# A change to a kernel

A Trainium2 kernel in raw Bass. Each change is traced through the code before it is run; then its result is given, and at the end why.

## The inputs

From the reference program:

~~~python
kernel_name = 'mk_conv_preact_d2_conv_nchw128_67c502'
_drawn_inputs = setup_inputs
def setup_inputs(seed: int = 0):
    np.random.seed(seed)
    _w = jnp.asarray
    def _rec_inputs():
        import jax
        import jax.numpy as jnp
        _gk = jax.random.key(seed)
        x = -0.000125 + 0.9999 * jax.random.normal(jax.random.fold_in(_gk, 1), (16, 128, 128, 128), jnp.float32)
        return x
    x = _rec_inputs()
    def _L0_conv_setup():
        import jax, jax.numpy as jnp
        import numpy as np
        key = jax.random.key(seed)
        k1, k2 = jax.random.split(key)
        x = jax.random.normal(k1, (16, 128, 128, 128), dtype=jnp.float32)
        weight = jax.random.normal(k2, (128, 128, 3, 3), dtype=jnp.float32)
        return {'x': x, 'weight': weight}
    _L0_conv_all = _L0_conv_setup()
    _L0_conv_in = {k: v for k, v in _L0_conv_all.items() if k in ('weight', )}
    del _L0_conv_all
    def _L1_conv_setup():
        import jax, jax.numpy as jnp
        import numpy as np
        key = jax.random.key(seed)
        k1, k2 = jax.random.split(key)
        z_e = jax.random.normal(k1, (32, 128, 64, 64), dtype=jnp.float32)
        embedding = jax.random.normal(k2, (512, 128), dtype=jnp.float32)
        return {'z_e': z_e, 'embedding': embedding}
    _L1_conv_all = _L1_conv_setup()
    _L1_conv_in = {k: v for k, v in _L1_conv_all.items() if k in ('embedding', )}
    del _L1_conv_all
    return {
        "x": x,
        "L0_conv_weight": _L0_conv_in["weight"],
        "L1_conv_embedding": _L1_conv_in["embedding"],
    }
def setup_inputs(seed=0):
    import zlib
    import numpy as np
    out = dict(_drawn_inputs(seed))
    spreads = {}
    factors = {}
    for name, (base, spread) in spreads.items():
        noise = np.random.default_rng([zlib.crc32(name.encode()), seed]).standard_normal(out[name].shape)
        drawn = base * np.exp(spread * noise) if base else spread * noise
        out[name] = jnp.asarray(drawn.astype(out[name].dtype))
    for name, factor in factors.items():
        out[name] = (out[name] * factor).astype(out[name].dtype)
    return out
~~~

## The kernel

This version passes the check below. Lines that stand in the diff are not repeated here, as marked.

~~~python
from contextlib import ExitStack
import numpy as np
import concourse.bass as bass
from concourse import mybir
F32 = mybir.dt.float32
F16 = mybir.dt.float16
I32 = mybir.dt.int32
U32 = mybir.dt.uint32
ALU = mybir.AluOpType
ACT = mybir.ActivationFunctionType
AX = mybir.AxisListType
P = 128
IMGS, H, W = 16, 128, 128
# ... lines 14 to 19 stand in the diff
CPI = H // ROWS
PPI = CPI // 2
PAIRS = IMGS * PPI
HALO = 2
# ... lines 24 to 34 stand in the diff
def constants():
    c = np.zeros((P, C_ALL), np.float32)
    c[:, C_ID:C_ID + P] = np.eye(P)
    c[:, C_GRP:C_GRP + P] = np.kron(np.eye(P // GROUP), np.full((GROUP, GROUP), 1.0 / GROUP))
    c[:, C_CODE:C_CODE + BLOCKS] = np.arange(P)[:, None] + P * np.arange(BLOCKS)[None, :]
    return c
def walk(eng, pair, gn):
    def span(lo, hi, on):
# ... lines 43 to 80 stand in the diff
def program(nc, x, weight, embedding, const, out):
    ctx = ExitStack()
    with ctx:
        def sb(name, shape, dt=F32):
            return ctx.enter_context(nc.sbuf_tensor(name, shape, dt))
        def pb(name, shape, dt=F32):
# ... lines 87 to 101 stand in the diff
        best = [sb(f"best{k}", [P, 8]) for k in range(2)]
# ... lines 103 to 146 stand in the diff
        score_done = sem("score_done")
        best_done = sem("best_done")
        place_done = sem("place_done")
        idx_done = sem("idx_done")
        idx_spread = sem("idx_spread")
        row_done = sem("row_done")
        onehot_done = sem("onehot_done")
        code_done = sem("code_done")
        out_done = sem("out_done")
        gn_dve = sem("gn_dve")
        gn_pe = sem("gn_pe")
        gn_act = sem("gn_act")
        gn_ready = [None, sem("gn_ready1"), sem("gn_ready2")]
        in_const, in_w, in_e = sem("in_const"), sem("in_w"), sem("in_e")
# ... lines 161 to 171 stand in the diff
            return 2 * m - 1 if k == 1 else 2 * m + 2
# ... lines 173 to 179 stand in the diff
        def _(sp):
            sp.dma_start(cst[:, :], const).then_inc(in_const, 16)
            sp.dma_start(w_nat.rearrange("p a b -> p (a b)"),
                         weight.rearrange("o c i j -> o (c i j)")).then_inc(in_w, 16)
            sp.dma_start(e_nat, embedding.rearrange("(b k) c -> k b c", k=P)).then_inc(in_e, 16)
            def load(p, h):
                if not (isinstance(p, int) and p == 0):
                    sp.wait_ge(loaded[h], 16 * p)
                sp.dma_start(slot(p, h), xv[:, p // PPI, p % PPI, h, :]).then_inc(loaded[h], 16)
            def store(p, h):
                sp.wait_ge(out_done, 2 * p + h + 1)
                sp.dma_start(ov[:, p // PPI, p % PPI, h, :], slot(p, h)).then_inc(stored[h], 16)
# ... lines 192 to 198 stand in the diff
                            sp.wait_ge(stored[h], 16 * (t + L_LOAD - RING + 1))
                        load(t + L_LOAD, h)
                    if f"out{h}" in on:
                        store(t - L_VQ if h else t - L_VQ - 1, 1 - h)
            walk_loads(sp, pair, lambda: sp.wait_ge(su_dve, SU_DONE))
            for h in range(2):
# ... lines 205 to 316 stand in the diff
                    nc.tensor.transpose(ps_t16[n % 2], src[:, tap, :],
                                        id16[:, :]).then_inc(su_pe, 1)
                    n += 1
            for b in range(BLOCKS):
                for part in range(2):
                    pe.wait_ge(su_dve, SU_SPLIT + n - 1)
                    nc.tensor.transpose(ps_t16[n % 2], eR[:, part, b, :],
                                        id16[:, :]).then_inc(su_pe, 1)
                    n += 1
            for b in range(BLOCKS):
                mm = nc.tensor.matmul(ps_score[0][:, b * P:(b + 1) * P], ones, diag[:, b, :],
# ... lines 328 to 350 stand in the diff
                                pe.wait_ge(zv_done, v + 1)
                            if not (isinstance(t, int) and TILES * v + q < 2):
                                pe.wait_ge(best_done, TILES * v + q - 1)
                            tile = slice(q * P, (q + 1) * P)
                            ps = ps_score[q % 2][:, :]
                            nc.tensor.matmul(ps, zv[h][:, 0, tile], eT[:, 0, :], start=True, stop=False)
                            nc.tensor.matmul(ps, zv[h][:, 0, tile], eT[:, 1, :], start=False, stop=False)
# ... lines 358 to 378 stand in the diff
                                mm = nc.tensor.matmul(ps_idx[:, r * P:(r + 1) * P],
# ... lines 380 to 393 stand in the diff
            walk(pe, pair, gn)
        @block.vector
        def _(dve):
            v = nc.vector
            steps = [0]
            def link(ins):
                steps[0] += 1
                ins.then_inc(su_dve, 1)
                dve.wait_ge(su_dve, steps[0])
            dve.wait_ge(in_w, 16)
            link(v.tensor_reduce(small[:, 4:5], w_nat.rearrange("p a b -> p (a b)"), AX.X, ALU.max,
                                 apply_absolute_value=True))
            dve.wait_ge(in_e, 16)
            link(v.tensor_reduce(small[:, 5:6], e_nat.rearrange("p a b -> p (a b)"), AX.X, ALU.max,
                                 apply_absolute_value=True))
            link(v.tensor_copy(small[:, 8:9], small[:, 5:6]))
            assert steps[0] == SU_EMAX
            dve.wait_ge(su_pool, 1)
            link(v.tensor_copy(small[:, 5:6], small[:, 9:10]))
            link(v.tensor_scalar(small[:, 4:6], small[:, 4:6], 2.0 ** -100, 2.0 ** 100, ALU.max, ALU.min))
            link(v.tensor_scalar(small[:, 10:12].bitcast(I32), small[:, 4:6].bitcast(I32), 0x7F800000,
                                 None, ALU.bitwise_and))
# ... lines 416 to 426 stand in the diff
            link(v.tensor_tensor(e_nat, e_sc, e_sc, ALU.mult))
            link(v.tensor_reduce(small[:, 12:16], e_nat, AX.X, ALU.add))
            dve.wait_ge(in_const, 16)
            for b in range(BLOCKS):
                link(v.tensor_scalar(diag[:, b, :], cst[:, C_ID:C_ID + P], small[:, 12 + b:13 + b],
                                     None, ALU.mult))
            link(v.memset(ones, 1.0))
            link(v.memset(best[0][:, :], 3.0e38))
            link(v.memset(best[1][:, :], 3.0e38))
# ... lines 436 to 442 stand in the diff
                                  ).then_inc(su_dve, 1)
                    n += 1
            for b in range(BLOCKS):
                for part in range(2):
                    dve.wait_ge(su_pe, n + 1)
                    v.tensor_copy(eT[:, part, b * P:(b + 1) * P], ps_t16[n % 2]
                                  ).then_inc(su_dve, 1)
                    n += 1
            dve.wait_ge(su_pe, n + 1)
# ... lines 452 to 491 stand in the diff
                        if "vq" not in on:
                            return
                        hold(dve, score_done, TILES * c + q + 1)
                        if not (isinstance(t, int) and TILES * c + q < 2):
                            hold(dve, place_done, TILES * c + q - 1)
                        v.tensor_tensor_reduce(scores[q % 2][:, :], ps_score[q % 2][:, :],
                                               code_bias[:, :], 1.0, -3.0e38, ALU.add, ALU.max,
                                               best[q % 2][:, 0:1]).then_inc(best_done, 1)
                    def find(q):
                        if "vq" not in on:
                            return
# ... lines 503 to 536 stand in the diff
                        hold(dve, code_done, w + 1)
                        y = slot(t - L_VQ if h else t - L_VQ - 1, 1 - h)
                        v.scalar_tensor_tensor(y, ps_code[:, :], code_scale, y,
                                               ALU.mult, ALU.add).then_inc(out_done, 1)
                    find(3)
                    if "vq" in on:
                        hold(dve, place_done, TILES * (c + 1))
                        if not (isinstance(t, int) and c < 2):
                            hold(dve, idx_spread, c - 1)
# ... lines 546 to 553 stand in the diff
    setup_over()
# ... lines 555 to 563 stand in the diff
    pair(PAIRS + L_VQ, {"out0"})
def kernel(x, L0_conv_weight, L1_conv_embedding):
    import concourse.bacc as bacc
    from concourse.bass_utils import run_bass_kernel_spmd
    nc = bacc.Bacc("TRN2", target_bir_lowering=False, num_devices=1)
    arrays, args = {}, []
    for name, a in (("x", x), ("weight", L0_conv_weight), ("embedding", L1_conv_embedding),
                    ("const", constants())):
        a = np.ascontiguousarray(a)
        arrays[f"in_{name}"] = a
        args.append(nc.dram_tensor(f"in_{name}", a.shape, mybir.dt.from_np(a.dtype),
                                   kind="ExternalInput").ap())
    args.append(nc.dram_tensor("out_0", x.shape, F32, kind="ExternalOutput").ap())
    program(nc, *args)
    r = run_bass_kernel_spmd(nc, [arrays], core_ids=[0])
    return r.results[0]["out_0"]
~~~

## The check

Each version is built for the chip and then run in the instruction-level simulator with its race detector on. The run must end, and the outputs must be finite and agree with the reference within bounds. A version can fail by a data race, a semaphore race, a deadlock, NaN or inf, wrong values, a read of memory that it has not written, or a refusal by the build. The simulator fills memory that was never written with NaN and refuses most reads of bytes that still belong to an earlier tile.

## Change 1, to the kernel above

~~~diff
--- before.py
+++ after.py
@@ -14,6 +14,10 @@
 CODES = 512
 BLOCKS = CODES // P
 TAPS = 9
+SEGS = 4
+KW = 3
+PROW = 2
+COUPLES = 2 * PROW
 ROWS = 4
 CH = ROWS * W
 TILES = CH // P
@@ -24,11 +28,11 @@
 GROUP = 4
 EPS = 1e-5
 L_STAT = PPI + 1
-L_LOAD = L_STAT + 2
+L_LOAD = L_STAT + 1
 L_VQZ = PPI + 1
 L_VQ = L_VQZ + 1
-RING = L_LOAD + L_VQ + 3
-ZS = 128.0
+RING = L_LOAD + L_VQ + 2
+ZS = 64.0
 WS = 256.0
 C_ID, C_GRP, C_CODE = 0, P, 2 * P
 C_ALL = 2 * P + BLOCKS
@@ -43,38 +47,42 @@
         with eng.Fori(lo, hi) as t:
             pair(t, on)
     front = {"stats1"}
-    conv = {"stats1", "convz", "conv", "evac0", "evac1"}
-    full = conv | {"vqz", "vq", "out0", "out1", "reuse"}
-    with eng.Fori(0, L_STAT - 1) as i:
+    conv = {"stats1", "convz", "conv", "end"}
+    full = conv | {"vqz", "vq", "out0", "out1"}
+    pair(-L_STAT, front)
+    with eng.Fori(1, L_STAT - 1) as i:
         pair(i - L_STAT, front)
-    gn(1, 0)
+    gn(1, 0, -1)
     pair(-1, {"stats1", "convz"}, first=True)
-    pair(0, conv - {"evac0"})
+    pair(0, conv - {"end"})
     pair(1, conv)
     span(2, 15, conv)
-    gn(1, 1)
+    gn(1, 1, 15)
     pair(15, conv, first=True)
-    pair(16, conv, mid=0)
+    pair(16, conv)
+    gn(2, 0, 17)
     pair(17, conv | {"vqz"})
     pair(18, conv | {"vqz", "vq", "out1"})
-    for t in range(19, 21):
-        pair(t, full - {"reuse"})
-    span(21, 31, full)
+    pair(19, full)
+    span(20, 31, full)
     with eng.Fori(1, IMGS - 2) as j:
-        gn(1, j + 1)
+        gn(1, j + 1, PPI * j + 15)
         pair(PPI * j + 15, full, first=True)
-        pair(PPI * j + 16, full, mid=j)
+        pair(PPI * j + 16, full)
+        gn(2, j, PPI * j + 17)
         with eng.Fori(PPI * j + 17, PPI * j + 31) as t:
             pair(t, full)
     late = full - {"stats1"}
     j = IMGS - 2
-    gn(1, j + 1)
+    gn(1, j + 1, PPI * j + 15)
     pair(PPI * j + 15, late, first=True)
-    pair(PPI * j + 16, late, mid=j)
+    pair(PPI * j + 16, late)
+    gn(2, j, PPI * j + 17)
     span(PPI * j + 17, PPI * j + 31, late)
     pair(PAIRS - 1, late - {"convz"})
     tail = {"vqz", "vq", "out0", "out1"}
-    pair(PAIRS, tail | {"evac0"}, mid=IMGS - 1)
+    pair(PAIRS, tail | {"end"})
+    gn(2, IMGS - 1, PAIRS + 1)
     span(PAIRS + 1, PAIRS + L_VQZ, tail)
     pair(PAIRS + L_VQZ, tail - {"vqz"})
     pair(PAIRS + L_VQ, {"out0"})
@@ -87,15 +95,18 @@
             return ctx.enter_context(nc.psum_tensor(name, shape, dt))
         def sem(name):
             return ctx.enter_context(nc.semaphore(name))
-        ring = sb("ring", [P, RING, 2, CH])
+        ring = sb("ring", [P, RING, COUPLES, 2, W])
         cst = sb("cst", [P, C_ALL])
         id16 = sb("id16", [P, P], F16)
-        wT = sb("wT", [P, 2, TAPS, P], F16)
+        wT = sb("wT", [P, 2, SEGS * KW, P], F16)
         eT = sb("eT", [P, 2, CODES], F16)
         eR = sb("eR", [P, 2, BLOCKS, P], F16)
         code_bias = sb("code_bias", [P, CODES])
-        z32c = [sb(f"z32c{h}", [P, CH]) for h in range(2)]
-        zc = [sb(f"zc{h}", [P, 2, ROWS + HALO, W + HALO], F16) for h in range(2)]
+        zb = sb("zb", [P, 2 * COUPLES + HALO, W + HALO])
+        t32 = [sb(f"t32{k}", [P, COUPLES, W + HALO]) for k in range(2)]
+        th = sb("th", [P, 2, SEGS, COUPLES, W + HALO], F16)
+        m1 = sb("m1", [P, COUPLES, W])
+        junk = [sb(f"junk{n}", [P, 2 * CH], mybir.dt.bfloat16) for n in range(2)]
         z32v = [sb(f"z32v{h}", [P, CH]) for h in range(2)]
         zv = [sb(f"zv{h}", [P, 2, CH], F16) for h in range(2)]
         scores = [sb(f"scores{k}", [P, CODES]) for k in range(2)]
@@ -103,44 +114,50 @@
         place = [sb(f"place{h}", [P, TILES, 8], U32) for h in range(2)]
         idx16 = [sb(f"idx16{h}", [P, TILES], F16) for h in range(2)]
         idx_row = [sb(f"idx_row{h}", [P, CH], F16) for h in range(2)]
-        onehot = [sb(f"onehot{h}", [P, BLOCKS, CH], F16) for h in range(2)]
-        stat = [None, sb("stat1", [P, CPI, 6]), sb("stat2", [P, CPI, 6])]
+        onehot = sb("onehot", [P, BLOCKS, CH], F16)
+        stat = [None, sb("stat1", [P, 2, PPI, 1]), sb("stat2", [P, 2, PPI, 1])]
+        neg_shift = [None, sb("neg_shift1", [P, 1]), sb("neg_shift2", [P, 1])]
+        next_shift = sb("next_shift", [P, 1])
         gn_ab = [None, sb("gn_ab1", [P, 2]), sb("gn_ab2", [P, 2])]
         gt = sb("gt", [P, 16])
         small = sb("small", [P, 16])
         conv_scale = small[:, 0:1]
         code_scale = small[:, 1:2]
+        neg_conv_scale = small[:, 3:4]
         def scratch(slot, shape):
             n = int(np.prod(shape))
             names = "abc"[:len(shape)]
-            flat = ring[:, slot:slot + 2].rearrange("p s h n -> p (s h n)")[:, 0:n]
+            flat = ring[:, slot:slot + 2].rearrange("p s c e w -> p (s c e w)")[:, 0:n]
             return flat.rearrange(f"p ({' '.join(names)}) -> p {' '.join(names)}",
                                   **{k: v for k, v in zip(names[1:], shape[1:])})
         S0 = L_LOAD + 1
         w_nat = scratch(S0, [P, TAPS])
         w_scaled = scratch(S0 + 2, [TAPS, P])
-        w_hi = scratch(S0 + 4, [TAPS, P // 2]).bitcast(F16)
-        w_lo = scratch(S0 + 6, [TAPS, P // 2]).bitcast(F16)
+        w_hi = scratch(S0 + 4, [SEGS * KW, P // 2]).bitcast(F16)
+        w_lo = scratch(S0 + 6, [SEGS * KW, P // 2]).bitcast(F16)
+        w_seg = scratch(S0 + 16, [SEGS * KW, P])
         e_nat = scratch(S0 + 8, [BLOCKS, P])
         e_sc = scratch(S0 + 10, [BLOCKS, P])
         diag = scratch(S0 + 12, [BLOCKS, P])
         ones = scratch(S0 + 14, [P])
-        ps_conv = [pb(f"ps_conv{h}", [P, CH]) for h in range(2)]
+        ps_m = [pb(f"ps_m{s}", [P, CH]) for s in range(SEGS)]
         ps_score = [pb(f"ps_score{k}", [P, CODES]) for k in range(2)]
         ps_idx = pb("ps_idx", [P, CH])
         ps_code = pb("ps_code", [P, CH])
-        ps_gn = pb("ps_gn", [P, 512])
+        ps_gn = ps_idx
         ps_t16 = [ps[:, 0:P // 2].bitcast(F16) for ps in (ps_idx, ps_code)]
         loaded = [sem(f"loaded{h}") for h in range(2)]
         stored = [sem(f"stored{h}") for h in range(2)]
         stat_done = [None, sem("stat1_done"), sem("stat2_done")]
-        z32c_done = sem("z32c_done")
-        zhc_done = sem("zhc_done")
-        zc_done = sem("zc_done")
-        hz_done = sem("hz_done")
-        hz_used = sem("hz_used")
-        conv_done = sem("conv_done")
+        zb_done = sem("zb_done")
+        t32_done = sem("t32_done")
+        thi_done = sem("thi_done")
+        th_done = sem("th_done")
+        seg_done = sem("seg_done")
+        m1_done = sem("m1_done")
+        xm_done = sem("xm_done")
         x1_done = sem("x1_done")
+        shift_done = sem("shift_done")
         z32v_done = sem("z32v_done")
         zhv_done = sem("zhv_done")
         zv_done = sem("zv_done")
@@ -161,11 +178,22 @@
         su_dve = sem("su_dve")
         su_pe = sem("su_pe")
         su_pool = sem("su_pool")
-        GN_DVE = 11
+        GN_DVE = 16
+        GN_MEANS, GN_DIST, GN_VAR = 5, 8, 9
         xv = x.rearrange("b c (k h r) w -> c b k h (r w)", h=2, r=ROWS)
         ov = out.rearrange("b c (k h r) w -> c b k h (r w)", h=2, r=ROWS)
+        def pixels(pair):
+            return ring[:, pair % RING, :, :, :].rearrange("p c e w -> p (c e w)")
         def slot(pair, h):
-            return ring[:, pair % RING, h, :]
+            return pixels(pair)[:, h * CH:(h + 1) * CH]
+        def rows(pair, e):
+            return ring[:, pair % RING, :, e, :]
+        d = [zb[:, 2 * (i // 2):2 * (i // 2) + 2 * COUPLES, :].rearrange(
+            "p (k e) w -> p k e w", e=2)[:, :, i % 2, :] for i in range(4)]
+        seg_input = [(d[1], d[2], ALU.add), (d[2], d[1], ALU.subtract),
+                     (d[0], d[2], ALU.subtract), (d[1], d[3], ALU.subtract)]
+        def couples(ps):
+            return ps[:, :].rearrange("p (k w) -> p k w", w=W)
         def gn_turn(k, m):
             if isinstance(m, int) and (k, m) in ((1, 0), (2, IMGS - 1)):
                 return 0 if k == 1 else 2 * m + 1
@@ -173,7 +201,7 @@
         def hold(eng, s, value):
             if not isinstance(value, int):
                 value = eng.to_reg(value)
-                eng.wait_ge(su_dve, SU_DONE)
+                eng.wait_ge(in_const, 16)
             eng.wait_ge(s, value)
         block = ctx.enter_context(nc.Block())
         @block.sync
@@ -192,7 +220,7 @@
             for p in range(L_LOAD - L_STAT):
                 for h in range(2):
                     load(p, h)
-            def pair(t, on, first=False, mid=None):
+            def pair(t, on, first=False):
                 for h in range(2):
                     if "stats1" in on and not (isinstance(t, int) and t + L_LOAD >= PAIRS):
                         if "reuse" in on:
@@ -205,112 +233,165 @@
                 sp.wait_ge(stored[h], 16 * PAIRS)
         @block.scalar
         def _(act):
-            def gn(k, m):
+            def gn(k, m, t):
                 turn = gn_turn(k, m)
-                act.wait_ge(gn_dve, GN_DVE * turn + 5)
+                hold(act, gn_dve, GN_DVE * turn + GN_VAR)
                 nc.scalar.activation(gt[:, 6:7], gt[:, 5:6], ACT.Sqrt).then_inc(gn_act, 1)
-            def pair(t, on, first=False, mid=None):
-                for h in range(2):
-                    if h == 1 and mid is not None:
-                        gn(2, mid)
-                    n, c = 2 * (t + 1) + h, 2 * (t - L_VQZ) + h
-                    w = c - 3
-                    if f"out{h}" in on:
-                        act.wait_ge(idx_spread, w + 1)
-                        if not (isinstance(t, int) and w < 2):
-                            act.wait_ge(onehot_done, w - 1)
-                        nc.scalar.copy(idx_row[1 - h][:, :], ps_idx[:, :]).then_inc(row_done, 1)
+            def shift1(p):
+                hold(act, loaded[0], 16 * (p + 1))
+                nc.scalar.mul(neg_shift[1][:, :], pixels(p)[:, 0:1], -1.0).then_inc(shift_done, 1)
+                hold(act, shift_done, p // PPI + 1)
+            def stats(k, p, last):
+                for k0, p0 in last:
+                    hold(act, stat_done[k0], 2 * (p0 + 1))
+                for n, func in enumerate((ACT.Identity, ACT.Square)):
+                    nc.scalar.activation(junk[n][:, :], pixels(p), func, bias=neg_shift[k][:, :],
+                                         accum_out=stat[k][:, n, p % PPI, :]
+                                         ).then_inc(stat_done[k], 1)
+            def row(t, h):
+                if f"out{h}" in row.on:
+                    w = 2 * (t - L_VQ) + h - 1
+                    hold(act, idx_spread, w + 1)
+                    if not (isinstance(t, int) and w < 2):
+                        hold(act, onehot_done, w - 1)
+                    nc.scalar.copy(idx_row[1 - h][:, :], ps_idx[:, :]).then_inc(row_done, 1)
+            scalars = dict(bias=gn_ab[1][:, 1:2], scale=gn_ab[1][:, 0:1])
+            def z_halo(t, first):
+                p = t + 1
+                if first:
+                    hold(act, gn_ready[1], p // PPI + 1)
+                if not (isinstance(t, int) and p == 0):
+                    hold(act, t32_done, SEGS * p)
+                    hold(act, zb_done, 3 * p)
+                if first:
+                    last = ring[:, (p + PPI - 1) % RING, COUPLES - 1, :, :]
+                    nc.scalar.activation(zb[:, 0:HALO, HALO:], last, ACT.Identity,
+                                         **scalars).then_inc(zb_done, 1)
+                else:
+                    nc.scalar.copy(zb[:, 0:HALO, :], zb[:, 2 * COUPLES:, :]).then_inc(zb_done, 1)
+            def z_rows(t, first):
+                p = t + 1
+                hold(act, zb_done, 3 * p + 1)
+                nc.scalar.activation(zb[:, HALO:, HALO:],
+                                     pixels(p).rearrange("p (r w) -> p r w", w=W), ACT.Identity,
+                                     **scalars).then_inc(zb_done, 1)
+                hold(act, zb_done, 3 * p + 2)
+                r0 = 0 if first else HALO
+                nc.scalar.copy(zb[:, r0:, 0:HALO], zb[:, r0:, W:]).then_inc(zb_done, 1)
+            def hi(t, s):
+                n = SEGS * (t + 1) + s
+                hold(act, t32_done, n + 1)
+                if not (isinstance(t, int) and t < 0):
+                    hold(act, seg_done, n - SEGS + 1)
+                nc.scalar.copy(th[:, 0, s, :, :], t32[s % 2][:, :, :]).then_inc(thi_done, 1)
+            def z_vq(t, h):
+                c = 2 * (t - L_VQZ) + h
+                hold(act, gn_ready[2], (t - L_VQZ) // PPI + 1)
+                if not (isinstance(t, int) and c < 2):
+                    hold(act, zv_done, c - 1)
+                nc.scalar.activation(z32v[h][:, :], slot(t - L_VQZ, h), ACT.Identity,
+                                     bias=gn_ab[2][:, 1:2], scale=gn_ab[2][:, 0:1]
+                                     ).then_inc(z32v_done, 1)
+            def hi_vq(t, h):
+                c = 2 * (t - L_VQZ) + h
+                if not (isinstance(t, int) and c < 2):
+                    hold(act, score_done, TILES * (c - 1))
+                hold(act, z32v_done, c + 1)
+                nc.scalar.copy(zv[h][:, 0, :], z32v[h][:, :]).then_inc(zhv_done, 1)
+            def pair(t, on, first=False):
+                row.on = on
+                if "convz" in on:
+                    z_halo(t, first)
+                row(t, 0)
+                if "convz" in on:
+                    z_rows(t, first)
+                if "conv" in on:
+                    hold(act, seg_done, SEGS * t + 1)
+                    if not (isinstance(t, int) and t < 1):
+                        hold(act, xm_done, 2 * t)
+                    nc.scalar.mul(m1[:, :, :], couples(ps_m[0]), conv_scale).then_inc(m1_done, 1)
+                if "convz" in on:
+                    hi(t, 0)
+                if "end" in on:
+                    hold(act, x1_done, 4 * t)
                     if "vqz" in on:
-                        act.wait_ge(gn_ready[2], (t - L_VQZ) // PPI + 1)
-                        if not (isinstance(t, int) and c < 2):
-                            act.wait_ge(zv_done, c - 1)
-                        nc.scalar.activation(z32v[h][:, :], slot(t - L_VQZ, h), ACT.Identity,
-                                             bias=gn_ab[2][:, 1:2], scale=gn_ab[2][:, 0:1]
-                                             ).then_inc(z32v_done, 1)
-                        if not (isinstance(t, int) and c < 2):
-                            act.wait_ge(score_done, TILES * (c - 1))
-                        act.wait_ge(z32v_done, c + 1)
-                        nc.scalar.copy(zv[h][:, 0, :], z32v[h][:, :]).then_inc(zhv_done, 1)
-                    if "convz" in on and first and h == 0:
-                        m = (t + 1) // PPI
-                        act.wait_ge(gn_ready[1], m + 1)
-                        if not (isinstance(t, int) and t < 0):
-                            act.wait_ge(zc_done, 3 * n)
-                        tail = slot(t + PPI, 1)[:, (ROWS - HALO) * W:CH]
-                        nc.scalar.activation(z32c[0][:, 0:HALO * W], tail, ACT.Identity,
-                                             bias=gn_ab[1][:, 1:2], scale=gn_ab[1][:, 0:1]
-                                             ).then_inc(hz_done, 1)
-                        if not (isinstance(t, int) and t < 0):
-                            act.wait_ge(conv_done, n - 1)
-                        act.wait_ge(hz_done, 2 * m + 1)
-                        nc.scalar.copy(zc[0][:, 0, 0:HALO, HALO:],
-                                       z32c[0][:, 0:HALO * W].rearrange("p (r w) -> p r w", w=W)
-                                       ).then_inc(hz_done, 1)
-                        act.wait_ge(hz_used, m + 1)
-                    if "convz" in on:
-                        if not (isinstance(t, int) and n < 2) and not (first and h == 0):
-                            act.wait_ge(zc_done, 3 * n)
-                        nc.scalar.activation(z32c[h][:, :], slot(t + 1, h), ACT.Identity,
-                                             bias=gn_ab[1][:, 1:2], scale=gn_ab[1][:, 0:1]
-                                             ).then_inc(z32c_done, 1)
-                    if "convz" in on:
-                        if not (isinstance(t, int) and n < 2):
-                            act.wait_ge(conv_done, n - 1)
-                        act.wait_ge(z32c_done, n + 1)
-                        nc.scalar.copy(zc[h][:, 0, HALO:, HALO:],
-                                       z32c[h][:, :].rearrange("p (r w) -> p r w", w=W)
-                                       ).then_inc(zhc_done, 1)
+                        hold(act, gn_ready[2], (t - 1) // PPI)
+                    stats(2, t - 1, [(1, t - 1 + L_STAT)] if "stats1" in on
+                          else [(1, PAIRS - 1), (2, t - 2)])
+                if "vqz" in on:
+                    z_vq(t, 0)
+                if "convz" in on:
+                    hi(t, 1)
+                if "vqz" in on:
+                    hi_vq(t, 0)
+                row(t, 1)
+                if "convz" in on:
+                    hi(t, 2)
+                if "stats1" in on:
+                    p = t + L_STAT
+                    if first:
+                        shift1(p)
+                    for h in range(2):
+                        hold(act, loaded[h], 16 * (p + 1))
+                    stats(1, p, [(2, t - 1)] if "end" in on else
+                          [] if isinstance(p, int) and p == 0 else [(1, p - 1)])
+                if "vqz" in on:
+                    z_vq(t, 1)
+                    hi_vq(t, 1)
+                if "convz" in on:
+                    hi(t, 3)
+            shift1(0)
             walk(act, pair, gn)
         @block.gpsimd
         def _(pool):
             pool.wait_ge(su_dve, SU_EMAX)
             nc.gpsimd.partition_all_reduce(small[:, 9:10], small[:, 8:9], P,
                                            bass.bass_isa.ReduceOp.max).then_inc(su_pool, 1)
-            def pair(t, on, first=False, mid=None):
-                for h in range(2):
-                    if "vqz" in on:
-                        n = 2 * (t - L_VQZ) + h
-                        if not (isinstance(t, int) and n < 2):
-                            hold(pool, score_done, TILES * (n - 1))
-                        hold(pool, zhv_done, n + 1)
-                        nc.gpsimd.tensor_tensor(zv[h][:, 1, :], z32v[h][:, :], zv[h][:, 0, :],
-                                                ALU.subtract).then_inc(zv_done, 1)
-                    if "convz" in on:
-                        n = 2 * (t + 1) + h
-                        body = z32c[h][:, :].rearrange("p (r w) -> p r w", w=W)
-                        if first and h == 0:
-                            m = (t + 1) // PPI
-                            hold(pool, hz_done, 2 * m + 2)
-                            nc.gpsimd.tensor_tensor(
-                                zc[0][:, 1, 0:HALO, HALO:],
-                                z32c[0][:, 0:HALO * W].rearrange("p (r w) -> p r w", w=W),
-                                zc[0][:, 0, 0:HALO, HALO:], ALU.subtract).then_inc(hz_used, 1)
-                        elif not (isinstance(t, int) and n < 2):
-                            hold(pool, conv_done, n - 1)
-                        if not (first and h == 0):
-                            hold(pool, zc_done, 3 * n)
-                            nc.gpsimd.tensor_copy(zc[h][:, :, 0:HALO, :],
-                                                  zc[1 - h][:, :, ROWS:, :]).then_inc(zc_done, 1)
-                        hold(pool, zhc_done, n + 1)
-                        nc.gpsimd.tensor_tensor(zc[h][:, 1, HALO:, HALO:], body,
-                                                zc[h][:, 0, HALO:, HALO:],
-                                                ALU.subtract).then_inc(zc_done, 1)
-                        if first and h == 0:
-                            hold(pool, hz_used, m + 1)
-                            hold(pool, zc_done, 3 * n + 1)
-                            for rows in (slice(0, HALO), slice(HALO, HALO + ROWS)):
-                                nc.gpsimd.tensor_copy(zc[h][:, :, rows, 0:HALO],
-                                                      zc[h][:, :, rows, W:]).then_inc(zc_done, 1)
-                        else:
-                            hold(pool, zc_done, 3 * n + 2)
-                            nc.gpsimd.tensor_copy(zc[h][:, :, HALO:, 0:HALO],
-                                                  zc[h][:, :, HALO:, W:]).then_inc(zc_done, 1)
-            walk(pool, pair, lambda k, m: None)
+            def transform(t, s):
+                p = t + 1
+                if s == 0:
+                    hold(pool, zb_done, 3 * (p + 1))
+                n = SEGS * p + s
+                if not (isinstance(n, int) and n < 2):
+                    hold(pool, th_done, n - 1)
+                a, b, op = seg_input[s]
+                nc.gpsimd.tensor_tensor(t32[s % 2][:, :, :], a, b, op).then_inc(t32_done, 1)
+            def lo(t, s):
+                hold(pool, thi_done, SEGS * (t + 1) + s + 1)
+                nc.gpsimd.tensor_tensor(th[:, 1, s, :, :], t32[s % 2][:, :, :], th[:, 0, s, :, :],
+                                        ALU.subtract).then_inc(th_done, 1)
+            def lo_vq(t, h):
+                hold(pool, zhv_done, 2 * (t - L_VQZ) + h + 1)
+                nc.gpsimd.tensor_tensor(zv[h][:, 1, :], z32v[h][:, :], zv[h][:, 0, :],
+                                        ALU.subtract).then_inc(zv_done, 1)
+            def pair(t, on, first=False):
+                if "convz" in on:
+                    transform(t, 0)
+                    transform(t, 1)
+                    lo(t, 0)
+                if "conv" in on:
+                    hold(pool, m1_done, t + 1)
+                    for e in range(2):
+                        nc.gpsimd.tensor_tensor(rows(t, e), rows(t, e), m1[:, :, :],
+                                                ALU.add).then_inc(xm_done, 1)
+                if "convz" in on:
+                    transform(t, 2)
+                    lo(t, 1)
+                if "vqz" in on:
+                    lo_vq(t, 0)
+                if "convz" in on:
+                    transform(t, 3)
+                    lo(t, 2)
+                if "vqz" in on:
+                    lo_vq(t, 1)
+                if "convz" in on:
+                    lo(t, 3)
+            walk(pool, pair, lambda k, m, t: None)
         @block.tensor
         def _(pe):
             pe.wait_ge(su_dve, SU_SPLIT)
             n = 0
-            for tap in range(TAPS):
+            for tap in range(SEGS * KW):
                 for part, src in enumerate((w_hi, w_lo)):
                     if n >= 2:
                         pe.wait_ge(su_dve, SU_SPLIT + n - 1)
@@ -328,23 +409,37 @@
                                       start=True, stop=True)
             mm.then_inc(su_pe, 1)
             pe.wait_ge(su_dve, SU_DONE)
-            def gn(k, m):
+            gn_read = []
+            def gn(k, m, t):
                 turn = gn_turn(k, m)
                 grp = cst[:, C_GRP:C_GRP + P]
-                pe.wait_ge(gn_dve, GN_DVE * turn + 1)
+                pe.wait_ge(gn_dve, GN_DVE * turn + GN_MEANS)
+                if not (isinstance(t, int) and t <= L_VQ):
+                    pe.wait_ge(row_done, 2 * (t - L_VQ) - 1)
                 nc.tensor.matmul(ps_gn[:, 0:2], grp, gt[:, 0:2], start=True, stop=True).then_inc(gn_pe, 1)
-                pe.wait_ge(gn_dve, GN_DVE * turn + 4)
+                pe.wait_ge(gn_dve, GN_DVE * turn + GN_DIST)
                 nc.tensor.matmul(ps_gn[:, 2:3], grp, gt[:, 4:5], start=True, stop=True).then_inc(gn_pe, 1)
-            products = [(i, j, wp, zp) for i in range(3) for j in range(3)
-                        for wp, zp in ((0, 0), (1, 0), (0, 1))]
-            cuts = [0, 7, 14, 21, 27]
-            def pair(t, on, first=False, mid=None):
+                gn_read[:] = [GN_DVE * turn + GN_VAR]
+            products = [(j, wp, zp) for j in range(KW) for wp, zp in ((0, 0), (1, 0), (0, 1))]
+            def segment(t, s, part):
+                if part == 0:
+                    pe.wait_ge(th_done, SEGS * t + s + 1)
+                    if not (isinstance(t, int) and t < 1):
+                        if s == 0:
+                            pe.wait_ge(m1_done, t)
+                        else:
+                            pe.wait_ge(x1_done, 4 * (t - 1) + s + 1)
+                for n in (range(5), range(5, len(products)))[part]:
+                    j, wp, zp = products[n]
+                    mm = nc.tensor.matmul(couples(ps_m[s]), wT[:, wp, KW * s + j, :],
+                                          th[:, zp, s, :, HALO - j:HALO - j + W],
+                                          start=(n == 0), stop=(n == len(products) - 1))
+                if part:
+                    mm.then_inc(seg_done, 1)
+            def pair(t, on, first=False):
                 for h in range(2):
-                    if h == 1 and mid is not None:
-                        gn(2, mid)
-                    u, v = 2 * t + h, 2 * (t - L_VQ) + h
+                    v = 2 * (t - L_VQ) + h
                     w = v - 1
-                    has_out = f"out{h}" in on
                     for q in range(TILES):
                         if "vq" in on:
                             if q == 0:
@@ -358,21 +453,11 @@
                             nc.tensor.matmul(ps, zv[h][:, 1, tile], eT[:, 0, :],
                                              start=False, stop=True).then_inc(score_done, 1)
                         if "conv" in on:
-                            if q == 0:
-                                pe.wait_ge(zc_done, 3 * (u + 1))
-                                if not (isinstance(t, int) and u < 2):
-                                    pe.wait_ge(x1_done, u - 1)
-                            for n in range(cuts[q], cuts[q + 1]):
-                                i, j, wp, zp = products[n]
-                                mm = nc.tensor.matmul(
-                                    ps_conv[h][:, :].rearrange("p (r w) -> p r w", w=W),
-                                    wT[:, wp, 3 * i + j, :],
-                                    zc[h][:, zp, HALO - i:HALO - i + ROWS, HALO - j:HALO - j + W],
-                                    start=(n == 0), stop=(n == len(products) - 1))
-                            if q == TILES - 1:
-                                mm.then_inc(conv_done, 1)
-                        if has_out and q == 0:
+                            segment(t, 2 * h + q // 2, q % 2)
+                        if f"out{h}" in on and q == 0:
                             pe.wait_ge(idx_done, w + 1)
+                            if gn_read:
+                                pe.wait_ge(gn_dve, gn_read.pop())
                             if not (isinstance(t, int) and w < 1):
                                 pe.wait_ge(row_done, w)
                             for r in range(TILES):
@@ -380,14 +465,14 @@
                                                       idx16[1 - h][:, r:r + 1].to_broadcast([P, P]),
                                                       id16[:, :], start=True, stop=True)
                             mm.then_inc(idx_spread, 1)
-                        if has_out and q == 2:
+                        if f"out{h}" in on and q == 2:
                             pe.wait_ge(onehot_done, w + 1)
                             if not (isinstance(t, int) and w < 1):
                                 pe.wait_ge(out_done, w)
                             for b in range(BLOCKS):
                                 for part in range(2):
                                     mm = nc.tensor.matmul(
-                                        ps_code[:, :], eR[:, part, b, :], onehot[1 - h][:, b, :],
+                                        ps_code[:, :], eR[:, part, b, :], onehot[:, b, :],
                                         start=(b == 0 and part == 0),
                                         stop=(b == BLOCKS - 1 and part == 1))
                             mm.then_inc(code_done, 1)
@@ -416,11 +501,20 @@
             link(v.reciprocal(small[:, 6:8], small[:, 10:12]))
             link(v.tensor_scalar(small[:, 6:8], small[:, 6:8], WS, None, ALU.mult))
             link(v.tensor_scalar(conv_scale, small[:, 10:11], 1.0 / (WS * ZS), None, ALU.mult))
+            link(v.tensor_scalar(neg_conv_scale, conv_scale, -1.0, None, ALU.mult))
             link(v.tensor_scalar(code_scale, small[:, 11:12], 1.0 / WS, None, ALU.mult))
             link(v.tensor_scalar(small[:, 2:3], small[:, 11:12], -0.5 * ZS / WS, None, ALU.mult))
             link(v.tensor_scalar(w_scaled, w_nat.rearrange("p c t -> p t c"), small[:, 6:7], None, ALU.mult))
-            link(v.tensor_copy(w_hi, w_scaled))
-            link(v.tensor_tensor(w_lo, w_scaled, w_hi, ALU.subtract))
+            f0, f1, f2 = (w_scaled[:, KW * i:KW * i + KW, :] for i in (2, 1, 0))
+            seg = [w_seg[:, KW * s:KW * s + KW, :] for s in range(SEGS)]
+            link(v.tensor_copy(seg[2], f0))
+            link(v.tensor_copy(seg[3], f2))
+            link(v.tensor_tensor(f0, f0, f2, ALU.add))
+            link(v.tensor_tensor(seg[0], f0, f1, ALU.add))
+            link(v.tensor_tensor(seg[1], f0, f1, ALU.subtract))
+            link(v.tensor_scalar(w_seg[:, 0:2 * KW, :], w_seg[:, 0:2 * KW, :], 0.5, None, ALU.mult))
+            link(v.tensor_copy(w_hi, w_seg))
+            link(v.tensor_tensor(w_lo, w_seg, w_hi, ALU.subtract))
             link(v.tensor_scalar(e_sc, e_nat, small[:, 7:8], None, ALU.mult))
             link(v.tensor_copy(eR[:, 0], e_sc))
             link(v.tensor_tensor(eR[:, 1], e_sc, eR[:, 0], ALU.subtract))
@@ -436,7 +530,7 @@
             link(v.tensor_copy(id16[:, :], cst[:, C_ID:C_ID + P]))
             assert steps[0] == SU_SPLIT
             n = 0
-            for tap in range(TAPS):
+            for tap in range(SEGS * KW):
                 for part in range(2):
                     dve.wait_ge(su_pe, n + 1)
                     v.tensor_copy(wT[:, part, tap, :], ps_t16[n % 2]
@@ -452,40 +546,52 @@
             v.tensor_scalar(code_bias[:, :], ps_score[0][:, :], small[:, 2:3], None,
                             ALU.mult).then_inc(su_dve, 1)
             dve.wait_ge(su_dve, SU_DONE)
-            def gn(k, m):
+            def gn(k, m, t):
                 turn = gn_turn(k, m)
                 at = [0]
                 def link(ins):
                     at[0] += 1
                     ins.then_inc(gn_dve, 1)
                     hold(dve, gn_dve, GN_DVE * turn + at[0])
-                hold(dve, stat_done[k], CPI * (m + 1))
-                link(v.bn_aggr(gt[:, 0:2], stat[k][:, :, :].rearrange("p c s -> p (c s)")))
+                hold(dve, stat_done[k], 2 * PPI * (m + 1))
+                link(v.tensor_reduce(gt[:, 0:2], stat[k][:, :, :, 0], AX.X, ALU.add))
+                link(v.tensor_scalar(gt[:, 0:2], gt[:, 0:2], 1.0 / (H * W), None, ALU.mult))
+                link(v.tensor_tensor(gt[:, 2:3], gt[:, 0:1], gt[:, 0:1], ALU.mult))
+                link(v.tensor_tensor(gt[:, 1:2], gt[:, 1:2], gt[:, 2:3], ALU.subtract))
+                link(v.tensor_tensor(gt[:, 0:1], gt[:, 0:1], neg_shift[k][:, :], ALU.subtract))
+                assert at[0] == GN_MEANS
                 hold(dve, gn_pe, 2 * turn + 1)
                 link(v.tensor_copy(gt[:, 8:10], ps_gn[:, 0:2]))
-                link(v.scalar_tensor_tensor(gt[:, 3:4], gt[:, 8:9], -1.0, gt[:, 0:1],
-                                            ALU.mult, ALU.add))
+                link(v.tensor_tensor(gt[:, 3:4], gt[:, 0:1], gt[:, 8:9], ALU.subtract))
                 link(v.tensor_tensor(gt[:, 4:5], gt[:, 3:4], gt[:, 3:4], ALU.mult))
+                assert at[0] == GN_DIST
                 hold(dve, gn_pe, 2 * turn + 2)
                 link(v.scalar_tensor_tensor(gt[:, 5:6], ps_gn[:, 2:3], EPS, gt[:, 9:10],
                                             ALU.add, ALU.add))
+                assert at[0] == GN_VAR
                 hold(dve, gn_act, turn + 1)
                 link(v.reciprocal(gt[:, 7:8], gt[:, 6:7]))
                 link(v.tensor_tensor(gt[:, 10:11], gt[:, 7:8], gt[:, 7:8], ALU.mult))
                 link(v.tensor_tensor(gt[:, 11:12], gt[:, 10:11], gt[:, 5:6], ALU.mult))
                 link(v.tensor_scalar(gt[:, 12:13], gt[:, 11:12], -0.5, 1.5, ALU.mult, ALU.add))
                 link(v.tensor_tensor(gt[:, 13:14], gt[:, 12:13], gt[:, 7:8], ALU.mult))
+                if k == 2:
+                    link(v.tensor_copy(neg_shift[2][:, :], next_shift[:, :]))
+                else:
+                    to = neg_shift[2] if isinstance(m, int) and m == 0 else next_shift
+                    link(v.tensor_scalar(to[:, :], gt[:, 0:1], -1.0, None, ALU.mult))
                 if not (isinstance(m, int) and m == 0):
-                    hold(dve, z32c_done if k == 1 else z32v_done, CPI * m)
+                    if k == 1:
+                        hold(dve, zb_done, 3 * PPI * m)
+                    else:
+                        hold(dve, z32v_done, CPI * m)
                 link(v.tensor_scalar(gn_ab[k][:, 0:1], gt[:, 13:14], ZS, None, ALU.mult))
                 assert at[0] == GN_DVE
                 v.scalar_tensor_tensor(gn_ab[k][:, 1:2], gt[:, 8:9], -1.0, gn_ab[k][:, 0:1],
                                        ALU.mult, ALU.mult).then_inc(gn_ready[k], 1)
-            def pair(t, on, first=False, mid=None):
+            def pair(t, on, first=False):
                 for h in range(2):
-                    if h == 1 and mid is not None:
-                        gn(2, mid)
-                    u, c = 2 * t + h, 2 * (t - L_VQ) + h
+                    c = 2 * (t - L_VQ) + h
                     w = c - 1
                     has_out = f"out{h}" in on
                     def top(q):
@@ -503,34 +609,36 @@
                         hold(dve, best_done, TILES * c + q + 1)
                         v.max_index(place[h][:, q, :], best[q % 2][:, :],
                                     scores[q % 2][:, :]).then_inc(place_done, 1)
+                    def add(p, s, e, scale, step):
+                        if step > 2:
+                            hold(dve, x1_done, 4 * p + step - 2)
+                        v.scalar_tensor_tensor(rows(p, e), couples(ps_m[s]), scale, rows(p, e),
+                                               ALU.mult, ALU.add).then_inc(x1_done, 1)
                     top(0)
-                    if f"evac{h}" in on:
-                        e = u - 1
-                        x1 = slot(t if h else t - 1, 1 - h)
-                        hold(dve, conv_done, e + 1)
-                        v.scalar_tensor_tensor(x1, ps_conv[1 - h][:, :], conv_scale, x1,
-                                               ALU.mult, ALU.add).then_inc(x1_done, 1)
+                    if "end" in on and h == 0:
+                        hold(dve, seg_done, SEGS * t)
+                        add(t - 1, 3, 1, neg_conv_scale, 4)
+                    if "conv" in on and h == 1:
+                        hold(dve, seg_done, SEGS * t + 2)
+                        hold(dve, xm_done, 2 * (t + 1))
+                        add(t, 1, 0, conv_scale, 1)
+                        add(t, 1, 1, neg_conv_scale, 2)
                     top(1)
                     find(0)
-                    if f"evac{h}" in on:
-                        hold(dve, x1_done, e + 1)
-                        v.bn_stats(stat[2][:, e % CPI, :], x1).then_inc(stat_done[2], 1)
                     if has_out:
                         hold(dve, row_done, w + 1)
-                        if not (isinstance(t, int) and w < 2):
-                            hold(dve, code_done, w - 1)
+                        if not (isinstance(t, int) and w < 1):
+                            hold(dve, code_done, w)
                         for b in range(BLOCKS):
-                            last = v.tensor_scalar(onehot[1 - h][:, b, :], idx_row[1 - h][:, :],
+                            last = v.tensor_scalar(onehot[:, b, :], idx_row[1 - h][:, :],
                                                    cst[:, C_CODE + b:C_CODE + b + 1], None,
                                                    ALU.is_equal)
                         last.then_inc(onehot_done, 1)
                     top(2)
                     find(1)
-                    if "stats1" in on:
-                        p = t + L_STAT
-                        hold(dve, loaded[h], 16 * (p + 1))
-                        v.bn_stats(stat[1][:, (2 * p + h) % CPI, :], slot(p, h)
-                                   ).then_inc(stat_done[1], 1)
+                    if "conv" in on and h == 1:
+                        hold(dve, seg_done, SEGS * t + 3)
+                        add(t, 2, 0, conv_scale, 3)
                     top(3)
                     find(2)
                     if has_out:
@@ -546,8 +654,8 @@
                         v.tensor_copy(idx16[h][:, :], place[h][:, :, 0]).then_inc(idx_done, 1)
             walk(dve, pair, gn)
 SU_EMAX = 3
-SU_SPLIT = 27
-SU_DONE = SU_SPLIT + 2 * (TAPS + BLOCKS) + 1
+SU_SPLIT = 34
+SU_DONE = SU_SPLIT + 2 * (SEGS * KW + BLOCKS) + 1
 def walk_loads(sp, pair, setup_over):
     with sp.Fori(0, L_STAT) as i:
         pair(i - L_STAT, {"stats1"})
@@ -555,9 +663,8 @@
     with sp.Fori(0, 18) as t:
         pair(t, {"stats1"})
     pair(18, {"stats1", "out1"})
-    for t in range(19, 21):
-        pair(t, {"stats1", "out0", "out1"})
-    with sp.Fori(21, PAIRS - L_LOAD) as t:
+    pair(19, {"stats1", "out0", "out1"})
+    with sp.Fori(20, PAIRS - L_LOAD) as t:
         pair(t, {"stats1", "out0", "out1", "reuse"})
     with sp.Fori(PAIRS - L_LOAD, PAIRS + L_VQ) as t:
         pair(t, {"out0", "out1"})
~~~

### Trace

**1. The hunks.**
- Constants: SEGS=4, KW=3, COUPLES=4; L_STAT=17, L_LOAD=18, L_VQ=18, RING=38 (was 40), ZS=64.
- `walk`: new phase sets, `gn` takes `t`, `gn(2, j)` now precedes pair 16j+17.
- Buffers: `ring` reshaped, `wT` 12 taps, new `zb`, `t32`, `th`, `m1`, `junk`, `neg_shift`, `next_shift`; single `onehot`; `stat` [P,2,16,1].
- Scratch `w_seg` at S0+16; PSUM `ps_m[0..3]`, `ps_gn = ps_idx`; new semaphores.
- Views `pixels`, `rows`, `d`, `seg_input`; `hold` waits on `in_const`.
- ScalarE: statistics, `zb`, `hi`, `m1`. GpSimd: `transform`, `lo`, m1 adds. TensorE: `segment`, `gn_read`.
- VectorE: weight transform, `gn`, `add`. SU_SPLIT=34; "reuse" from pair 20.

**2. Counts.** Nine links are added and two removed: 27+7=34. SU_DONE=34+32+1=67. `gn` has 5 links, then 3 (8), 1 (9), 5 (14), the shift (15) and `gn_ab` (16), which matches the asserts. Turns in walk order: gn(1,0)=0, gn(1,1)=1, gn(2,0)=2, gn(1,2)=3, gn(2,1)=4, up to gn(1,15)=29, gn(2,14)=30, gn(2,15)=31. The sequence has no gap.

**3. Space.** PSUM: 4+2+1+1 = 8 banks. SBUF bytes per partition: ring 155648, cst 1040, id16 256, wT 6144, eT 2048, eR 2048, code_bias 2048, zb 5200, t32 4160, th 8320, m1 2048, junk 4096, z32v 4096, zv 4096, scores 4096, best 64, place 256, idx16 16, idx_row 2048, onehot 4096, stat 256, small tiles 156. The sum is 212236. The Trainium skill ("SBUF — State Buffer") gives about 208 KiB (about 212,800) usable, so about 600 bytes remain for alignment. It fits narrowly.

**4. Scratch.** S0=19, so `w_seg` holds slots 35–36 of 38. Before `setup_over()` the loads are pair 0, then p=i+1 for i≤16: slots 0–17. Slots 19 and up load after SU_DONE.

**5. Ring reuse.** At t=20, p=38 lands in slot 0 and waits `stored[h] >= 16*(20+18-38+1)=16`, the store of pair 0. Half 0 of pair 0 is stored at t=18, half 1 at t=19. Both precede the wait.

The halo needs the unmodified last pair of the image: `z_halo(15, first)` reads pair 31, whose statistics ran at t=14 (ScalarE held `loaded`) and whose conv adds come at t=31. Its previous writer is the load alone.

**6. Winograd arithmetic.** `zb` rows 0–1 are the halo. An output row y uses rows y-2, y-1, y = d0, d1, d2 with taps i=2, 1, 0 = f0, f1, f2. Even row = (d0-d2)f0 + (d1+d2)(f0+f1+f2)/2 + (d2-d1)(f0-f1+f2)/2 = segments 2+0+1. Odd row = seg0 − seg1 − seg3. The code adds m1 to both rows, +ps_m[1] and −ps_m[1], +ps_m[2] to e=0, −ps_m[3] to e=1. `seg[2]` copies f0 before f0 is overwritten. For `d[3]` the slice is rows 2:10 with e=1, rows 3,5,7,9, inside `zb`.

**7. `zb`.** For p=0: halo (zb_done 1), rows (2), wrap with r0=0 (3). All 10×130 elements are written before `hold(pool, zb_done, 3)`. For p=1, `t32_done >= 4` covers GpSimd's four reads and `zb_done >= 3` the source rows. `z_rows` waits 3p+1 before overwriting rows 8–9. The pixel read precedes the adds of pair p through zb_done → t32 → th → seg → m1.

**8. `t32`, `th`, `ps_m`, `m1`.** `transform` n waits `th_done >= n-1`, the `lo` of n−2, the last reader of that `t32`. `hi` waits `seg_done >= n-3`, segment n−4; `lo` inherits it through `thi_done`. `segment` s=1,2,3 waits x1_done 4(t−1)+2, +3, +4, the steps that read those banks; s=0 waits `m1_done >= t`. `m1` is rewritten after `xm_done >= 2t`. In `add`, step 3 waits step 1 and step 4 waits step 2, same rows. Steps 1 and 2 touch different rows. The final step 4 runs at pair 256 under "end": x1_done 1024.

**9. A cycle in the steady pair?** ScalarE's m1 needs segment 4t, which needs th_done 4t+1 and m1_done t, both from pair t−1. `hi(t,1)` needs seg 4t+2, which sits behind TensorE's out0 at q=2 (`onehot_done`, from `row(t,0)`, issued earlier). `row(t,1)` needs `idx_spread` at h=1, q=0, which needs th_done 4t+3 (pair t−1) and `idx_done` from VectorE h=0. VectorE's adds at h=1 need `xm_done`, behind `lo(t,0)` and `hi(t,0)`, which follows m1. `hi(t,3)` needs segment 3 at h=1 q=3; the out1 matmuls before it need `row(t,1)`, already issued. `hold(act, x1_done, 4t)` needs only top(0) and segment 3 of t−1. No wait points forward into its own chain.

**10. `ps_gn = ps_idx`.** gn(2,1) at t=33 waits `row_done >= 29`. The last spread is pair 32, h=1, w=28, so its copy is done. For gn(2,0), t=17≤18 and nothing has been spread yet. Is the next spread held until VectorE has read? `gn_read.pop()` gives `gn_dve >= 16*turn+9`, the last read. The pop falls in the pair just after `gn`, including the `Fori` bodies, where the wait is emitted once. The turn-2 value pops at pair 18. Values left by gn(1,0) and gn(1,1) are overwritten, and the next `gn` waits on a later `gn_dve` count. The second matmul waits GN_DIST, after the copy of columns 0:2.

**11. Statistics.** gn(1,1) precedes pair 15 and needs stat1 count 64: p=31, from t=14. `shift1(32)` at t=15 rewrites `neg_shift[1]`; VectorE's read is covered by `gn_ready[1] >= 2` in `z_halo`, and the stats(1,31) reads by `stat_done` through the same chain. stats(2,16) at t=17 waits `gn_ready[2] >= 1`, which covers the `stat[2]` read and the `neg_shift[2]` copy. stats(2,0) reads `neg_shift[2]`, written in gn(1,0). `next_shift` is written in gn(1,1) before gn(2,0) copies it. At gn(2,15) the copy is stale, and no statistics follow. Variance: E[(x−s)²]−E[x−s]², mean restored by subtracting `neg_shift`.

**12. `junk`.** Both calls write `junk[0]` and `junk[1]`. stats(2,t−1) waits (1,t+16), the preceding call; stats(1,t+17) waits (2,t−1). At t=241: (1,255) and (2,239). Each call waits for the one before. The two activations of one call use different `junk` and `stat` elements, but back-to-back accumulator outputs are new; the Trainium skill does not say how they interact.

**13. `hold` and `onehot`.** `in_const` stays at 16 after one DMA, so the wait is unambiguous. ScalarE now uses `to_reg`; register limits are not printed. `onehot` w waits `code_done >= w`, the previous reader; four writes touch separate blocks. The removed `hz_*`, `zc_done` and `conv_done` waits leave with their buffers. `conv_scale` reaches ScalarE through `seg_done`, after SU_DONE.

**14. Weighing.** No fault follows from the printed lines. The riskiest new access is the `ps_idx` bank shared with `gn`, closed by `pe.wait_ge(row_done, 2 * (t - L_VQ) - 1)` and `pe.wait_ge(gn_dve, gn_read.pop())`. The remaining risk is a build refusal from the margin of about 600 bytes or registers. The forecast is a pass.

Verdict before the run: it passes the check (chance of passing: 66 in 100).

### Result

The version failed with a semaphore race.

~~~text
SemaphoreRace: SP (I-7252) waits for semaphore $102 stored0 >= 16, which can be met by SP (I-149) (incremented it to 16) and also by SP (I-157) (incremented it to 32): on hardware the wait may pass after either.
~~~

## Trying a fix

SP's reuse wait asks `stored0 >= 16`: at t=20 the count is 16*(20+18-38+1)=16, for pair 0's half-0 store. Program order of those stores is `store(0, 0)` at t=18 (I-149, to 16) and `store(1, 0)` at t=19 (I-157, to 32). Both are issued before the wait, and nothing orders the second completion after the first, so the engines' single increments from both can make up 16 while part of pair 0 is unread. The change set it off with `RING = L_LOAD + L_VQ + 2` and reuse from pair 20: one pair less of slack. `stored1` has the same pattern. A repair can order each half's increments. `load` already chains itself on `loaded[h]`; doing so in `store` serves both halves and every iteration, and keeps the 38-slot ring.

~~~diff
--- before.py
+++ after.py
@@ -216,4 +216,6 @@
                 sp.dma_start(slot(p, h), xv[:, p // PPI, p % PPI, h, :]).then_inc(loaded[h], 16)
             def store(p, h):
+                if not (isinstance(p, int) and p == 0):
+                    sp.wait_ge(stored[h], 16 * p)
                 sp.wait_ge(out_done, 2 * p + h + 1)
                 sp.dma_start(ov[:, p // PPI, p % PPI, h, :], slot(p, h)).then_inc(stored[h], 16)
~~~

Store p of a half is now issued only after its p earlier stores completed, so at most one increment per half is open. The new wait's own count is everything issued, and an increment beyond the reuse wait's count is ordered after the counted ones. Pairs 0 skip the wait; the earlier stores need nothing from SP afterwards, so no cycle arises. No SBUF is added. Later image boundaries, the tail and the numerical bounds remain untested and carry the risk. Chance of passing: 77 in 100.

The patched version passed the check.

The run confirms that the chained `store` closes the reported race and that the reuse from pair 20 then passes; it ran in the simulator, not on a chip. The patch cures the fault on both halves. It gives up the overlap of two stores of one half, since each now waits for the one before it. The 38-slot ring and the first reuse at t=20 stay.

## Why change 1 failed

The rule is in the Trainium skill ("DMA: Bandwidth & Descriptors"): two DMAs in flight on one semaphore can fill a count together.

Before the change the first reuse wait came at t=21. SP had by then waited `loaded[0] >= 16*39` for load 38, issued after pair 0's store, and that page says a semaphore write lands after its engine's earlier writes. This likely protected it (not run). After the change the first such load, 37, is waited only inside `load(38, 0)`, after the `stored` wait.

On a chip the wait can pass while part of pair 0's store is still open. Within one ring the write of load 38 still comes after that store's read, and both DMAs are issued from SP over the same 128 partitions. Nothing orders them across engines, so slot 0 could be overwritten too early where the two DMAs put the same bytes on different engines.

The trace in hindsight. Step 5 went wrong. Its numbers are right (wait 16 at t=20, slot 0), but its first paragraph closed on "Half 0 of pair 0 is stored at t=18, half 1 at t=19. Both precede the wait." That took issue order as proof and did not list the other increments of `stored[0]`. Running `pair(19, {"stats1", "out0", "out1"})` for h=1 would have shown a second +16 before the wait. The contrast was printed: `load` waits for its predecessor on `loaded[h]`, while `store` waits only for `out_done`. The cut from `+ 3` to `+ 2` in RING called for the question of what the lost trip had ordered. Step 14's "No fault follows from the printed lines" is therefore false. The counts of steps 2, 3 (212236 bytes), 4 and 10 hold on a recount. The patched version supplies in `store` the wait that `load` already had.

To carry over. When a ring is shortened or a reuse wait moves earlier, list every DMA that raises the waited semaphore, and mark those whose increments the wait counts. Unless the waiting engine already knows the counted ones complete, each other increment must be ordered after the wait, or after the increments that the wait counts.
